# A change to a kernel

A Trainium2 kernel in raw Bass. Each change is traced through the code before it is run; then its result is given, and at the end why.

## The inputs

The reference program's inputs, by name, type and shape:

~~~text
x: float32 [8, 128, 16, 16]
L0_conv_Wq: float32 [128, 128]
L0_conv_bq: float32 [128]
L0_conv_Wk: float32 [128, 128]
L0_conv_bk: float32 [128]
L0_conv_Wv: float32 [128, 128]
L0_conv_bv: float32 [128]
L1_conv_w_in: float32 [256, 128]
L1_conv_b_in: float32 [256]
L1_conv_dw_w: float32 [224, 1, 7, 7]
L1_conv_dw_b: float32 [224]
L1_conv_pw0_w: float32 [64, 32]
L1_conv_pw0_b: float32 [64]
L1_conv_pw1_w: float32 [128, 64]
L1_conv_pw1_b: float32 [128]
L1_conv_w_out: float32 [128, 128]
L1_conv_b_out: float32 [128]
~~~

## The kernel

This version passes the check below. Parts that the changes do not touch are left out, as marked.

~~~python
from contextlib import ExitStack
# ... lines 2 to 58 stand in the diff
        out[name] = (at, at + n)
        at += n
# ... lines 61 to 66 stand in the diff
            return ctx.enter_context(nc.sbuf_tensor(name, shape, dt))
        def sem(name):
            return ctx.enter_context(nc.semaphore(name))
        x_sb = sb("x_sb", [C, B, H, W])
        x1 = sb("x1", [C, B, H, W])
        x1n = sb("x1n", [C, B, HW])
# ... lines 73 to 143 stand in the diff
        mean2 = sb("mean2", [C, B])
# ... lines 145 to 151 stand in the diff
        unread = bank[5]
        def ecol(name, rows=C):
            a, b = E_COL[name]
            return e_sb[0:rows, a:b]
        def lcol(name, rows=C):
            a, b = L_COL[name]
# ... lines 158 to 164 stand in the diff
        normed_done, qk_ps, v_ps, q_done, k_done, v_done = (
            sem("normed_done"), sem("qk_ps"), sem("v_ps"), sem("q_done"), sem("k_done"), sem("v_done"))
        score_ps, score_done, exp_done, pnorm_done = sem("score_ps"), sem("score_done"), sem("exp_done"), sem("pnorm_done")
        pT_ps, pT_done, o_ps = sem("pT_ps"), sem("pT_done"), sem("o_ps")
        ysum_done, mean2_ps, v2_done, var2_ps = sem("ysum_done"), sem("mean2_ps"), sem("v2_done"), sem("var2_ps")
# ... lines 170 to 233 stand in the diff
            for k in range(NCH):
# ... lines 235 to 268 stand in the diff
                             x1[:, first:end].rearrange("c b h w -> c b (h w)")).then_inc(stored, 16)
            sp.wait_ge(stored, 16 * 4)
        @block.gpsimd
        def _(pool):
            for n, k in enumerate(POOL_CHUNKS):
                im, half = slice(k * IPC, (k + 1) * IPC), slice(n * IPC, (n + 1) * IPC)
                pool.wait_ge(x_in[k], 16)
                xs = x_sb[:, im].rearrange("p b h w -> p (b h w)").rearrange("p (n s) -> p n s", s=2)
                nc.gpsimd.tensor_tensor(pairs[:, half], xs[:, :, 0], xs[:, :, 1], ALU.add).then_inc(pairs_done, 1)
                pool.wait_ge(pairs_done, n + 1)
# ... lines 279 to 321 stand in the diff
            for k in range(NCH):
# ... lines 323 to 338 stand in the diff
            act.wait_ge(gavg_in, 16)
            nc.scalar.activation(warm[:, 0:1], g_sb[:, 0:1], ACT.Sqrt)
            act.wait_ge(early_in, 16)
            act.wait_ge(var_ps, 1)
            nc.scalar.activation(std[:, :], psV[:, 0:B], ACT.Sqrt, bias=ecol("eps")).then_inc(std_done, 1)
            nc.scalar.activation(warm[:, 1:2], g_sb[:, 0:1], ACT.Exp)
            act.wait_ge(qk_ps, 1)
            nc.scalar.activation(q_sb[:, :], psQ[:, 0:C], ACT.Identity, bias=ecol("bq")).then_inc(q_done, 1)
            act.wait_ge(score_done, 1)
            nc.scalar.activation(probs[:, :], score[:, :], ACT.Exp, bias=nmax[:, :], accum_out=rsum[:, :]
                                 ).then_inc(exp_done, 1)
# ... lines 350 to 362 stand in the diff
            act.wait_ge(affine_done, 1)
            for b in ACT_IMAGES:
                if b // IPC in POOL_RESIDUAL:
# ... lines 366 to 409 stand in the diff
                               ).then_inc(y_done[0], 1)
        @block.vector
        def _(dve):
            steps = [0]
            def mark(ins):
                steps[0] += 1
                ins.then_inc(dve_step, 1)
                return steps[0]
            def link(ins):
                dve.wait_ge(dve_step, mark(ins))
            for k in range(NCH):
                dve.wait_ge(x_in[k], 16)
                for b in range(k * IPC, (k + 1) * IPC):
                    nc.vector.bn_stats(st[:, b, :], x_sb[:, b, :, :].rearrange("p h w -> p (h w)")
                                       ).then_inc(stats_done, 1)
            def column_sums(k):
                im = slice(k * IPC, (k + 1) * IPC)
                return nc.vector.tensor_reduce(
                    colsum[:, im], x_sb[:, im].rearrange("p b h (v s) -> p b h v s", s=S), AX_X, ALU.add)
# ... lines 429 to 431 left out
            link(nc.vector.tensor_tensor(dev[:, :, :], st[:, :, 1:6:3],
                                         psM[:, 0:B].unsqueeze(2).to_broadcast([C, B, 2]), ALU.subtract))
            link(nc.vector.tensor_tensor(dev2[:, :, :], dev[:, :, :], dev[:, :, :], ALU.mult))
            nc.vector.scalar_tensor_tensor(vpart[:, :, :], st[:, :, 2:6:3], 2.0 / HW, dev2[:, :, :],
                                           ALU.mult, ALU.add).then_inc(vpart_done, 1)
            dve.wait_ge(colsum_pool, len(POOL_CHUNKS))
            link(nc.vector.tensor_reduce(
                sums[:, 0, :, :], colsum[:, :, :, :].rearrange("p b (u s) v -> p (b u) v s", s=S), AX_X, ALU.add))
            def centre(half):
                return nc.vector.scalar_tensor_tensor(
                    centred[:, half, :, :], sums[:, half, :, :], 1.0 / H,
                    psM[:, 0:B].unsqueeze(2).to_broadcast([C, B, H]), ALU.mult, ALU.subtract)
            def normalise(half):
                nc.vector.tensor_tensor(normed[:, half, :, :], centred[:, half, :, :],
                                        a1[:, :].unsqueeze(2).to_broadcast([C, B, H]), ALU.mult
# ... lines 447 to 451 left out
            link(nc.vector.tensor_reduce(sums[:, 1, :, :], colsum[:, :, :, :], AX_X, ALU.add))
            dve.wait_ge(early_in, 16)
            dve.wait_ge(qk_ps, 2)
            nc.vector.tensor_scalar(k_sb[:, :], psK[:, 0:C], ecol("bk"), None, ALU.add).then_inc(k_done, 1)
            link(centre(1))
            dve.wait_ge(score_ps, 1)
            link(nc.vector.scalar_tensor_tensor(score[:, :], psS[:, 0:C], float(C) ** -0.5, ecol("offmask"),
                                                ALU.mult, ALU.add))
            nc.vector.tensor_reduce(nmax[:, :], score[:, :], AX_X, ALU.max, negate=True).then_inc(score_done, 1)
# ... lines 461 to 464 left out
            nc.vector.tensor_scalar(vbias[:, :], ecol("bv"), float(W), None, ALU.mult).then_inc(vbias_done, 1)
            dve.wait_ge(exp_done, 1)
            link(nc.vector.reciprocal(rinv[:, :], rsum[:, :]))
            nc.vector.tensor_scalar(pnorm[:, :], probs[:, :], rinv[:, :], None, ALU.mult).then_inc(pnorm_done, 1)
            link(nc.vector.tensor_tensor(mdiff[:, :], mdiff[:, :], mdiff[:, :], ALU.mult))
            nc.vector.scalar_tensor_tensor(m2[:, :], mdiff[:, :], HW / 4.0, m2[:, :], ALU.mult, ALU.add)
            link(nc.vector.scalar_tensor_tensor(rcen[:, :, :], msum[:, :].unsqueeze(2).to_broadcast([C, B, H]),
                                                -W / 2.0, sums[:, 1, :, :], ALU.mult, ALU.add))
            dve.wait_ge(pT_ps, 1)
            nc.vector.tensor_copy(pT[:, :], psP[:, 0:C]).then_inc(pT_done, 1)
            squared = mark(nc.vector.tensor_tensor(rcen[:, :, :], rcen[:, :, :], rcen[:, :, :], ALU.mult))
            dve.wait_ge(vbias_done, 1)
            xrow_there = mark(nc.vector.tensor_scalar(xrow[:, :, :], sums[:, 1, :, :], 1.0 / W, vbias[:, :],
                                                      ALU.mult, ALU.add))
            dve.wait_ge(dve_step, squared)
            rsq_there = mark(nc.vector.tensor_reduce(rsq[:, :], rcen[:, :, :], AX_X, ALU.add))
            dve.wait_ge(o_ps, 1)
            dve.wait_ge(dve_step, xrow_there)
            yrow_there = mark(nc.vector.scalar_tensor_tensor(
                yrow[:, :, :].rearrange("p b h -> p (b h)"), psO[:, 0:C], float(W),
                xrow[:, :, :].rearrange("p b h -> p (b h)"), ALU.mult, ALU.add))
            dve.wait_ge(dve_step, rsq_there)
            within_there = mark(nc.vector.scalar_tensor_tensor(within[:, :], rsq[:, :], -1.0 / W, m2[:, :],
                                                               ALU.mult, ALU.add))
            dve.wait_ge(dve_step, yrow_there)
            nc.vector.tensor_reduce(ysum[:, :], yrow[:, :, :], AX_X, ALU.add).then_inc(ysum_done, 1)
            nc.vector.tensor_scalar(o_sb[:, :, :].rearrange("p b h -> p (b h)"), psO[:, 0:C], ecol("bv"),
                                    float(W), ALU.add, ALU.mult).then_inc(o_done, 1)
            dve.wait_ge(dve_step, within_there)
            nc.vector.tensor_scalar(within[:, :], within[:, :], 0.0, None, ALU.max)
            dve.wait_ge(o_done, 1)
            def residual(k):
                im = slice(k * IPC, (k + 1) * IPC)
                return nc.vector.tensor_tensor(
                    x1[:, im].rearrange("p b h w -> p (b h) w"), x_sb[:, im].rearrange("p b h w -> p (b h) w"),
                    o_sb[:, im].rearrange("p b h -> p (b h)").unsqueeze(2).to_broadcast([C, IPC * H, W]), ALU.add)
            dve.wait_ge(mean2_ps, 1)
            link(nc.vector.scalar_tensor_tensor(yd[:, :, :], psM[:, 0:B].unsqueeze(2).to_broadcast([C, B, H]),
                                                -8.0 / (GN * H), yrow[:, :, :], ALU.mult, ALU.add))
            link(nc.vector.tensor_tensor(yd2[:, :, :], yd[:, :, :], yd[:, :, :], ALU.mult))
            link(nc.vector.tensor_reduce(yq[:, :], yd2[:, :, :], AX_X, ALU.add))
            nc.vector.scalar_tensor_tensor(v2[:, :], yq[:, :], float(W), within[:, :], ALU.mult, ALU.add
                                           ).then_inc(v2_done, 1)
            nc.vector.tensor_scalar(mean2[:, :], psM[:, 0:B], 8.0 / (GN * H), None, ALU.mult)
# ... lines 509 to 511 left out
            for b in range(B):
                if b // IPC in POOL_RESIDUAL:
                    dve.wait_ge(x1_pool, POOL_RESIDUAL.index(b // IPC) + 1)
                if b not in ACT_IMAGES:
                    nc.vector.tensor_scalar(x1n[:, b, :], x1[:, b, :, :].rearrange("p h w -> p (h w)"),
                                            mean2[:, b:b + 1], a2[:, b:b + 1], ALU.subtract, ALU.mult
                                            ).then_inc(x1n_dve, 1)
# ... lines 519 to 565 stand in the diff
                    ecol("pw1_b"), image(dw[2], b), ALU.add, ALU.mult).then_inc(h2_done, 1)
            dve.wait_ge(x1_biased, NCH)
            for b in range(B // 2, B):
                dve.wait_ge(out_ps, b + 1)
                nc.vector.tensor_tensor(x1[:, b], x1[:, b], last_out(b), ALU.add).then_inc(y_done[1], 1)
        @block.tensor
        def _(pe):
            mm = nc.tensor.matmul
            gavg = g_sb[:, :]
            def keep_warm(n):
                for _ in range(n):
                    mm(unread[:, 0:C], gavg, gavg, start=True, stop=True)
# ... lines 578 to 580 left out
            mm(psM[:, 0:B], gavg, st[:, :, 1], start=True, stop=False)
            mm(psM[:, 0:B], gavg, st[:, :, 4], start=False, stop=True).then_inc(mean_ps, 1)
            keep_warm(WARM[1])
            pe.wait_ge(vpart_done, 1)
            mm(psV[:, 0:B], gavg, vpart[:, :, 0], start=True, stop=False)
            mm(psV[:, 0:B], gavg, vpart[:, :, 1], start=False, stop=True).then_inc(var_ps, 1)
# ... lines 587 to 589 left out
            mm(psQ[:, 0:C], ecol("wq"), normed[:, 0, :, :], start=True, stop=True).then_inc(qk_ps, 1)
            mm(psK[:, 0:C], ecol("wk"), normed[:, 0, :, :], start=True, stop=True).then_inc(qk_ps, 1)
            pe.wait_ge(q_done, 1)
            pe.wait_ge(k_done, 1)
            mm(psS[:, 0:C], q_sb[:, :], k_sb[:, :], start=True, stop=True).then_inc(score_ps, 1)
            keep_warm(WARM[3])
            pe.wait_ge(normed_done, 2)
            mm(psVt[:, 0:C], normed[:, 1, :, :], ecol("wv"), start=True, stop=True).then_inc(v_ps, 1)
            keep_warm(WARM[4])
            pe.wait_ge(pnorm_done, 1)
            nc.tensor.transpose(psP[:, 0:C], pnorm[:, :], ecol("ident")).then_inc(pT_ps, 1)
            pe.wait_ge(pT_done, 1)
            pe.wait_ge(v_done, 1)
            mm(psO[:, 0:C], v_sb[:, :], pT[:, :], start=True, stop=True).then_inc(o_ps, 1)
            keep_warm(WARM[5])
            pe.wait_ge(ysum_done, 1)
            mm(psM[:, 0:B], gavg, ysum[:, :], start=True, stop=True).then_inc(mean2_ps, 1)
            keep_warm(WARM[6])
            pe.wait_ge(v2_done, 1)
            mm(psV[:, 0:B], gavg, v2[:, :], start=True, stop=True).then_inc(var2_ps, 1)
            keep_warm(WARM[7])
            pe.wait_ge(late_in, 16)
            for b in range(IPC):
                pe.wait_ge(x1n_dve, b + 1)
                ins = mm(bank[0][:, b * HW:(b + 1) * HW], lcol("w_in")[:, 0:C], x1n[:, b, :], start=True, stop=True)
            ins.then_inc(inA_ps, 1)
            for k in range(1, NCH):
                pe.wait_ge(x1n_dve, x1n_need[k][0])
                pe.wait_ge(x1n_act, x1n_need[k][1])
                mm(bank[k][:, :], lcol("w_in")[:, 0:C], x1n[:, k * IPC:(k + 1) * IPC, :], start=True, stop=True
                   ).then_inc(inA_ps, 1)
# ... lines 621 to 651 stand in the diff
                   start=True, stop=False)
            for b in range(B):
                pe.wait_ge(h2_done, b + 1)
                mm(last_out(b), lcol("w_out"), image(dw[2], b), start=(b >= B // 2),
                   stop=(b >= B // 2 or b % IPC == IPC - 1)).then_inc(out_ps, 1)
def kernel(**inputs):
    import numpy as np
    import concourse.bacc as bacc
    from concourse.bass_utils import run_bass_kernel_spmd
    a = {k: np.ascontiguousarray(v) for k, v in inputs.items()}
    L0 = {k[8:]: v for k, v in a.items() if k.startswith("L0_conv_")}
    L1 = {k[8:]: v for k, v in a.items() if k.startswith("L1_conv_")}
    p = np.arange(C)
    same_group = (p[:, None] // GN == p[None, :] // GN)
    same_image = (p[:, None] // H == p[None, :] // H)
    early = np.zeros((C, E_N), np.float32)
    late = np.zeros((C, L_N), np.float32)
# ... lines 669 to 702 stand in the diff
    out = nc.dram_tensor("out_0", (B, C, H, W), F32, kind="ExternalOutput").ap()
    build(nc, *args, out)
    r = run_bass_kernel_spmd(nc, [{f"in_{n}": v for n, v in arrays.items()}], core_ids=[0])
    return r.results[0]["out_0"]
~~~

## The check

Each version is built for the chip and then run in the instruction-level simulator with its race detector on. The run must end, and the outputs must be finite and agree with the reference within bounds. A version can fail by a data race, a semaphore race, a deadlock, NaN or inf, wrong values, a read of memory that it has not written, or a refusal by the build. The simulator fills memory that was never written with NaN and refuses most reads of bytes that still belong to an earlier tile.

## Change 1, to the kernel above

~~~diff
--- before.py
+++ after.py
@@ -2,57 +2,45 @@
 import concourse.bass as bass
 from concourse import mybir
 F32 = mybir.dt.float32
-F32R = mybir.dt.float32r
 ALU = mybir.AluOpType
 ACT = mybir.ActivationFunctionType
 AX_X = mybir.AxisListType.X
 C = 128
 B, H, W = 8, 16, 16
 HW = H * W
-NTOK = B * HW
 S = 4
 GN = 4
 K = 7
 PAD = K // 2
-GC = C // H
-PITCH = W + PAD
-ROW = 160
 BW = B * W
 CH = 512
-NCH = NTOK // CH
+NCH = 4
 IPC = CH // HW
-QUAD = 4
 EPS = 1e-5
+OFF_BLOCK = -1e30
 POOL_CHUNKS = (0, 1, 3)
-POOL_RESIDUAL_AT = 3
 POOL_RESIDUAL = (1, 2, 3)
 ACT_IMAGES = (3, 5, 7)
 WARM = (6, 2, 6, 5, 2, 3, 3, 5)
-DVE_BLOCKS = [(0, c) for c in range(5, GC)] + [(3, c) for c in range(6)]
-POOL_BLOCKS = [(q, c) for q in (1, 2) for c in range(GC)]
-ACT_BLOCKS = [(0, c) for c in range(5)] + [(3, c) for c in range(6, GC)] + [(q, c) for q in (4, 5) for c in range(GC)]
-ACT_HEAD = 5
-COUT = 16
-H0_TWICE_AT = 9
-H0_HI_AT, PW0_AFTER, P0_AT, H1_HI_AT = 6, 14, 15, 17
-ROWS = IPC * H + (IPC - 1) * PAD
-STACK = PAD + (ROWS + 2 * PAD) * PITCH
-OFF_BLOCK = -1e30
 DIMS = (C // 4, C // 2, C)
-DVE_CH = 32
-DVE_AT = DIMS[2] - DVE_CH
-MOVED_BY_DVE = (0, 1)
-ACCS = 2
-PARTS = ((0, 0, 4, 0, 32), (1, 0, 4, 0, 64), (1, 32, 4, 1, 0), (2, 0, DVE_AT // GC, 1, 32))
-GROUPS = [(part, j) for part in PARTS for j in range(part[2])]
-G0 = [[part[0] for part, _ in GROUPS].index(s) for s in range(3)]
-NGR = [[part[0] for part, _ in GROUPS].count(s) for s in range(3)]
-NG = sum(NGR)
-NQ = NG // QUAD
-EARLY = [("wq", C), ("wk", C), ("wv", C), ("ident", C), ("offmask", C), ("blk", GC),
+T = 4
+CPT = C // (T * H)
+SIDE = C // T
+GCH = T * CPT
+RCH = T * GCH
+ROUNDS = [(s, n) for s in range(3) for n in range(DIMS[s] // RCH)]
+NR = len(ROUNDS)
+NG = NR * T
+SETS = 8 // T
+TAP_ORDER = (3, 0, 1, 2, 4, 5, 6)
+ROUNDS_OF = [[r for r, (s, _) in enumerate(ROUNDS) if s == st] for st in range(3)]
+PW0_AFTER = 4
+H0_AFTER = 3
+POOL_BACK = 4
+EARLY = [("wq", C), ("wk", C), ("wv", C), ("ident", C), ("offmask", C),
          ("bq", 1), ("bk", 1), ("bv", 1), ("b_inA", 1), ("b_inB", 1), ("pw0_b", 1), ("pw1_b", 1),
          ("b_out", 1), ("eps", 1), ("dw_b", NG)]
-LATE = [("dve_taps", K * K), ("dve_bias", 1), ("w_in", 2 * C), ("pw0", DIMS[1]), ("pw1", C), ("w_out", C)]
+LATE = [("w_in", 2 * C), ("pw0", DIMS[1]), ("pw1", C), ("w_out", C)]
 def columns(layout):
     at, out = 0, {}
     for name, n in layout:
@@ -61,6 +49,10 @@
     return out, at
 E_COL, E_N = columns(EARLY)
 L_COL, L_N = columns(LATE)
+def in_place(n, j, i, c):
+    return n * RCH + j + T * (CPT * i + c)
+def out_place(n, i, j, c):
+    return n * RCH + i + T * (CPT * j + c)
 def build(nc, x, gavg, early, late, taps, out):
     with ExitStack() as ctx:
         def sb(name, shape, dt=F32):
@@ -73,71 +65,47 @@
         g_sb = sb("g_sb", [C, C])
         e_sb = sb("e_sb", [C, E_N])
         l_sb = sb("l_sb", [C, L_N])
-        taps_sb = sb("taps_sb", [C, NG, K, H])
-        toep = sb("toep", [C, NG, K, GC, H])
-        abcA = sb("abcA", [C, H, ROW])
-        abcB = sb("abcB", [C, H, ROW])
-        cin = sb("cin", [C, NG, ROW])
-        cout = x1n[:, :, :].rearrange("p b n -> p (b n)").rearrange("p (g n) -> p g n", n=BW)
-        dw = [sb("dw0", [C, H, BW]),
-              x_sb[:, :, :, :].rearrange("p b h w -> p (b h w)").rearrange("p (h n) -> p h n", h=H),
-              sb("dw2", [C, H, BW])]
-        abcU = sb("abcU", [C, NCH, STACK])
-        stack = sb("stack", [C, STACK])
-        acc = sb("acc", [C, ACCS, ROWS, W])
-        summed = sb("summed", [C, IPC, HW])
-        p0 = abcA[:, :, :].rearrange("p h r -> p (h r)")[0:DIMS[1], 0:NTOK].rearrange("p (k h n) -> p k h n", k=NCH, h=H)
-        dwU = abcU[:, :, :].rearrange("p k n -> p (k n)")[:, 0:NTOK].rearrange(
-            "p (b h w) -> p b h w", b=B, h=H)
-        parts = sb("parts", [C, H, BW], F32R)
-        parts0 = parts[:, :, :].rearrange("p h n -> p (h n)").rearrange("p (k n) -> p k n", k=NCH)
-        pw0_parts = sb("pw0_parts", [C, DIMS[1]], F32R)
-        pw1_hi, pw1_lo = (sb(n, [2 * DIMS[1], C], F32R) for n in ("pw1_hi", "pw1_lo"))
-        room = [[t[:, :, :].rearrange("p h n -> p (h n)"), 0] for t in (dw[0], dw[2])]
-        def tmp(*shape):
-            n = 1
-            for d in shape:
-                n *= d
-            r = next(r for r in room if r[1] + n <= NTOK)
-            at, r[1] = r[1], r[1] + n
-            names = "abc"[:len(shape)]
-            dims = {m: d for m, d in zip(names, shape)}
-            return r[0][:, at:at + n].rearrange(f"p ({' '.join(names)}) -> p {' '.join(names)}", **dims)
+        toep = sb("toep", [C, NR, T, K, SIDE])
+        abcA = sb("abcA", [C, H, BW])
+        abcB = sb("abcB", [C, H, BW])
+        cin = sb("cin", [C, NG, BW])
+        cout = sb("cout", [C, NG, BW])
+        dw = [sb("dw0", [C, H, BW]), sb("dw1", [C, H, BW]), sb("dw2", [C, H, BW])]
         st = sb("st", [C, B, 6])
-        colsum = tmp(B, H, S)
-        sums = tmp(2, B, H)
-        pairs = tmp(len(POOL_CHUNKS) * IPC, HW // 2)
+        colsum = sb("colsum", [C, B, H, S])
+        sums = sb("sums", [C, 2, B, H])
+        pairs = sb("pairs", [C, len(POOL_CHUNKS) * IPC, HW // 2])
         dev = sb("dev", [C, B, 2])
         dev2 = sb("dev2", [C, B, 2])
         vpart = sb("vpart", [C, B, 2])
         std = sb("std", [C, B])
         warm = sb("warm", [C, 3])
         a1 = sb("a1", [C, B])
-        centred = tmp(2, B, H)
-        normed = tmp(2, B, H)
-        q_sb = tmp(C)
-        k_sb = tmp(C)
-        v_sb = tmp(C)
-        score = tmp(C)
+        centred = sb("centred", [C, 2, B, H])
+        normed = sb("normed", [C, 2, B, H])
+        q_sb = sb("q_sb", [C, C])
+        k_sb = sb("k_sb", [C, C])
+        v_sb = sb("v_sb", [C, C])
+        score = sb("score", [C, C])
         nmax = sb("nmax", [C, 1])
-        probs = tmp(C)
+        probs = sb("probs", [C, C])
         rsum = sb("rsum", [C, 1])
         rinv = sb("rinv", [C, 1])
-        pnorm = tmp(C)
-        pT = tmp(C)
-        o_sb = tmp(B, H)
+        pnorm = sb("pnorm", [C, C])
+        pT = sb("pT", [C, C])
+        o_sb = sb("o_sb", [C, B, H])
         mdiff = sb("mdiff", [C, B])
         msum = sb("msum", [C, B])
         m2 = sb("m2", [C, B])
-        rcen = tmp(B, H)
+        rcen = sb("rcen", [C, B, H])
         rsq = sb("rsq", [C, B])
         within = sb("within", [C, B])
         vbias = sb("vbias", [C, 1])
-        xrow = tmp(B, H)
-        yrow = tmp(B, H)
+        xrow = sb("xrow", [C, B, H])
+        yrow = sb("yrow", [C, B, H])
         ysum = sb("ysum", [C, B])
-        yd = tmp(B, H)
-        yd2 = tmp(B, H)
+        yd = sb("yd", [C, B, H])
+        yd2 = sb("yd2", [C, B, H])
         yq = sb("yq", [C, B])
         v2 = sb("v2", [C, B])
         std2 = sb("std2", [C, B])
@@ -145,7 +113,6 @@
         a2 = sb("a2", [C, B])
         b2 = sb("b2", [C, B])
         bank = [ctx.enter_context(nc.psum_tensor(f"bank{i}", [C, CH], F32)) for i in range(8)]
-        conv_bank = [bank[4], bank[5], bank[6]]
         psM, psV = bank[6], bank[7]
         psQ, psK, psVt, psS = bank[0], bank[1], bank[2], bank[3]
         psP, psO = bank[4], bank[0]
@@ -158,7 +125,7 @@
             return l_sb[0:rows, a:b]
         x_in = [sem(f"x_in{i}") for i in range(NCH)]
         gavg_in, early_in, late_in = sem("gavg_in"), sem("early_in"), sem("late_in")
-        taps_in = [sem(f"taps_in{i}") for i in range(3)]
+        taps_in = [sem(f"taps_in{r}") for r in range(NR)]
         pairs_done, colsum_pool = sem("pairs_done"), sem("colsum_pool")
         stats_done, mean_ps, vpart_done, var_ps = sem("stats_done"), sem("mean_ps"), sem("vpart_done"), sem("var_ps")
         std_done, std2_done = sem("std_done"), sem("std2_done")
@@ -170,64 +137,55 @@
         affine_done, vbias_done = sem("affine_done"), sem("vbias_done")
         x1n_dve, x1n_act = sem("x1n_dve"), sem("x1n_act")
         inA_ps, inB_ps, inA_done, inB_done = sem("inA_ps"), sem("inB_ps"), sem("inA_done"), sem("inB_done")
-        toep_dve, toep_pool, toep_act = sem("toep_dve"), sem("toep_pool"), sem("toep_act")
-        inU_done, stack_in, tap_step, stack_done, stack_back = (
-            sem("inU_done"), sem("stack_in"), sem("tap_step"), sem("stack_done"), sem("stack_back"))
-        moved_dve, moved_act = sem("moved_dve"), sem("moved_act")
-        h0_twice = [sem("h0_twice_01"), sem("h0_twice_23")]
-        p0_done, h1_hi_done, h1_lo_done = sem("p0_done"), sem("h1_hi_done"), sem("h1_lo_done")
-        pw_hi_done, pw_lo_done = sem("pw_hi_done"), sem("pw_lo_done")
-        h0_hi_done, h0_lo_done = sem("h0_hi_done"), sem("h0_lo_done")
-        o_done, x1_pool, x1_biased = sem("o_done"), sem("x1_pool"), sem("x1_biased")
         cin_in = [sem(f"cin_in{g}") for g in range(NG)]
-        conv_ps, conv_done = sem("conv_ps"), sem("conv_done")
+        conv_ps, conv_act, conv_dve = sem("conv_ps"), sem("conv_act"), sem("conv_dve")
         dw_in = [sem(f"dw_in{i}") for i in range(3)]
         h0_done, pw0_ps, h1_done, pw1_ps, h2_done, out_ps = (
             sem("h0_done"), sem("pw0_ps"), sem("h1_done"), sem("pw1_ps"), sem("h2_done"), sem("out_ps"))
+        o_done, x1_pool, x1_biased = sem("o_done"), sem("x1_pool"), sem("x1_biased")
         y_done = [sem("y_act"), sem("y_dve")]
         stored = sem("stored")
         dve_step = sem("dve_step")
-        pads_done = sem("pads_done")
         x1n_need = []
         for k in range(NCH):
             upto = range((k + 1) * IPC)
             x1n_need.append((len([b for b in upto if b not in ACT_IMAGES]), len([b for b in upto if b in ACT_IMAGES])))
-        def inner(t):
-            return t[:, :, PAD:PAD + B * PITCH].rearrange("p h (b s) -> p b h s", s=PITCH)[:, :, :, 0:W]
         def pair(t, k):
             return t[:, :, k * IPC * W:(k + 1) * IPC * W]
-        def channels(tile, first, g):
-            (_, _, n, _, _), j = GROUPS[g]
-            return tile[first + j:first + j + n * (GC - 1) + 1:n, :, :]
-        def send_back(queue, g):
-            stage, first = GROUPS[g][0][0:2]
-            queue.dma_start(channels(dw[stage], first, g), cout[:, g % COUT, :]).then_inc(dw_in[stage], 16)
         def image(t, b):
             return t[:, :, b * W:(b + 1) * W]
+        def by_image(t, k):
+            return pair(t, k).rearrange("p h (b w) -> p b h w", w=W)
         def last_out(b):
             i, at = ((4 + b // IPC, b % IPC * HW) if b < B // 2 else ((6, 7, 0, 1)[b - B // 2], 0))
             return bank[i][:, at:at + HW].rearrange("p (h w) -> p h w", h=H)
-        def move_back(copy, k, done):
-            copy(pair(dw[2][DVE_AT:C], k).rearrange("p h (b w) -> p b h w", w=W),
-                 dwU[DVE_AT:C, k * IPC:(k + 1) * IPC]).then_inc(done, 1)
-        def parts_of(k, s):
-            return parts0[:, k].rearrange("p (h n) -> p h n", h=H) if s == 0 else pair(parts, k)
-        def take_first_bits(k, s):
-            return nc.scalar.copy(parts_of(k, s)[0:DIMS[s]], pair(dw[s][0:DIMS[s]], k))
-        def take_last_bits(k, s):
-            return nc.gpsimd.tensor_tensor(parts_of(k, s)[DIMS[s]:2 * DIMS[s]], pair(dw[s][0:DIMS[s]], k),
-                                           parts_of(k, s)[0:DIMS[s]].bitcast(F32), ALU.subtract)
-        def cout_free(eng, g):
-            if g >= COUT:
-                s = GROUPS[g - COUT][0][0]
-                eng.wait_ge(dw_in[s], 16 * NGR[s])
-        def wait_matrices(eng, q):
-            for blocks, done in ((DVE_BLOCKS, toep_dve), (POOL_BLOCKS, toep_pool), (ACT_BLOCKS, toep_act)):
-                if any(b[0] == q for b in blocks):
-                    eng.wait_ge(done, 1 + max(i for i, b in enumerate(blocks) if b[0] == q))
-        def matrices_at(q, c):
-            at = slice(q * QUAD, (q + 1) * QUAD)
-            return toep[:, at, :, c, :], taps_sb[:, at], ecol("blk")[:, c:c + 1]
+        def pw0_bank(k):
+            return bank[4 + k]
+        def conv_bank(r, i):
+            return bank[r % SETS * T + i]
+        ACT_BANKS, DVE_BANKS = range(T // 2), range(T // 2, T)
+        PER = T // 2
+        def source(r, j):
+            s, n = ROUNDS[r]
+            tile, first = ((abcA, DIMS[0]), (abcA, 2 * DIMS[0]), (abcB, 0))[s]
+            at = first + in_place(n, j, 0, 0)
+            return tile[at:at + T * (GCH - 1) + 1:T]
+        def target(r, i):
+            s, n = ROUNDS[r]
+            at = out_place(n, i, 0, 0)
+            return dw[s][at:at + T * (GCH - 1) + 1:T]
+        def wait_evicted(eng, r, i):
+            if i in ACT_BANKS:
+                eng.wait_ge(conv_act, r * PER + i + 1)
+            else:
+                eng.wait_ge(conv_dve, r * PER + i - PER + 1)
+        def send_back(eng, r, i):
+            wait_evicted(eng, r, i)
+            eng.dma_start(target(r, i), cout[:, r * T + i, :]).then_inc(dw_in[ROUNDS[r][0]], 16)
+        def conv_bias(r, i):
+            at = E_COL["dw_b"][0] + r * T + i
+            return e_sb[:, at:at + 1]
+        BACK = [16 * T * len(ROUNDS_OF[s]) for s in range(3)]
         block = ctx.enter_context(nc.Block())
         @block.sync
         def _(sp):
@@ -235,34 +193,18 @@
                 sp.dma_start(x_sb[:, k * IPC:(k + 1) * IPC, :, :].rearrange("c b h w -> c b (h w)"),
                              x[k * IPC:(k + 1) * IPC].rearrange("b c h w -> c b (h w)")).then_inc(x_in[k], 16)
             sp.dma_start(e_sb[:, :], early).then_inc(early_in, 16)
-            for s in range(3):
-                sp.dma_start(taps_sb[:, G0[s]:G0[s] + NGR[s]], taps[:, G0[s]:G0[s] + NGR[s]]).then_inc(taps_in[s], 16)
             sp.dma_start(l_sb[:, :], late).then_inc(late_in, 16)
-            sp.wait_ge(pads_done, 1)
-            def send_stack(k):
-                sp.wait_ge(inU_done, k + 1)
-                sp.dma_start(stack[k:k + NCH * (DVE_CH - 1) + 1:NCH, :], abcU[DVE_AT:C, k, :]).then_inc(stack_in, 16)
-            for k in range(NCH - 1):
-                send_stack(k)
-            for g in range(NG):
-                tile, first = GROUPS[g][0][3:5]
-                sp.wait_ge((inA_done, inB_done)[tile], NCH)
-                sp.dma_start(cin[:, g, :], channels((abcA, abcB)[tile], first, g)).then_inc(cin_in[g], 16)
-                if g == 0:
-                    send_stack(NCH - 1)
-            for g in range(G0[1], NG):
-                if g == NG - 2:
-                    sp.wait_ge(stack_done, 1)
-                    sp.dma_start(dwU[DVE_AT:C].rearrange("p b h w -> p (b h w)"),
-                                 summed[:, :, :].rearrange("p b n -> p (b n)")).then_inc(stack_back, 16)
-                sp.wait_ge(conv_done, g + 1)
-                send_back(sp, g)
-                if g - H0_TWICE_AT in range(NCH // 2):
-                    n = g - H0_TWICE_AT
-                    sp.wait_ge(h0_lo_done, 2 * n + 2)
-                    sp.dma_start(parts0[C // 2:C, 2 * n:2 * n + 2].bitcast(F32),
-                                 parts0[0:C // 2, 2 * n:2 * n + 2].bitcast(F32)
-                                 ).then_inc(h0_twice[n], 16)
+            for r in range(NR):
+                sp.dma_start(toep[:, r], taps[:, r]).then_inc(taps_in[r], 16)
+            for r in range(NR):
+                sp.wait_ge(inA_done if ROUNDS[r][0] < 2 else inB_done, NCH)
+                for j in range(T):
+                    sp.dma_start(cin[:, r * T + j, :], source(r, j)).then_inc(cin_in[r * T + j], 16)
+            for r in range(POOL_BACK, NR - 1):
+                for i in range(T):
+                    send_back(sp, r, i)
+            for i in ACT_BANKS:
+                send_back(sp, NR - 1, i)
             for first, end, done, n in [(0, 2, 0, 1), (2, 4, 0, 2), (4, 6, 1, 2), (6, 8, 1, 4)]:
                 sp.wait_ge(y_done[done], n)
                 sp.dma_start(out[first:end].rearrange("b c h w -> c b (h w)"),
@@ -279,43 +221,14 @@
                 ps = pairs[:, half].rearrange("p b n -> p (b n)").rearrange("p (n s) -> p n s", s=2)
                 nc.gpsimd.tensor_tensor(colsum[:, im].rearrange("p b h v -> p (b h v)"), ps[:, :, 0], ps[:, :, 1],
                                         ALU.add).then_inc(colsum_pool, 1)
-            nc.gpsimd.memset(abcA[:, :, :], 0.0)
-            nc.gpsimd.memset(abcB[:, :, :], 0.0)
-            nc.gpsimd.memset(abcU[:, :, :], 0.0).then_inc(pads_done, 1)
+            pool.wait_ge(o_done, 1)
+            for k in POOL_RESIDUAL:
+                im = slice(k * IPC, (k + 1) * IPC)
+                nc.gpsimd.tensor_tensor(
+                    x1[:, im].rearrange("p b h w -> p (b h) w"), x_sb[:, im].rearrange("p b h w -> p (b h) w"),
+                    o_sb[:, im].rearrange("p b h -> p (b h)").unsqueeze(2).to_broadcast([C, IPC * H, W]),
+                    ALU.add).then_inc(x1_pool, 1)
             pool.wait_ge(early_in, 16)
-            for n, (q, c) in enumerate(POOL_BLOCKS):
-                if n == POOL_RESIDUAL_AT:
-                    pool.wait_ge(o_done, 1)
-                    for k in POOL_RESIDUAL:
-                        im = slice(k * IPC, (k + 1) * IPC)
-                        nc.gpsimd.tensor_tensor(
-                            x1[:, im].rearrange("p b h w -> p (b h) w"), x_sb[:, im].rearrange("p b h w -> p (b h) w"),
-                            o_sb[:, im].rearrange("p b h -> p (b h)").unsqueeze(2).to_broadcast([C, IPC * H, W]),
-                            ALU.add).then_inc(x1_pool, 1)
-                pool.wait_ge(taps_in[1], 16)
-                block_at, taps_at, mask = matrices_at(q, c)
-                nc.gpsimd.tensor_scalar(block_at, taps_at, mask, 1.0, ALU.mult, ALU.mult).then_inc(toep_pool, 1)
-            pool.wait_ge(pw_hi_done, 2)
-            pool.wait_ge(toep_pool, len(POOL_BLOCKS))
-            nc.gpsimd.tensor_tensor(pw0_parts[C // 2:C, :], lcol("pw0", C // 2), pw0_parts[0:C // 2, :].bitcast(F32),
-                                    ALU.subtract).then_inc(pw_lo_done, 1)
-            pool.wait_ge(pw_lo_done, 1)
-            nc.gpsimd.tensor_tensor(pw1_lo[:, :], lcol("pw1"), pw1_hi[:, :].bitcast(F32), ALU.subtract
-                                    ).then_inc(pw_lo_done, 1)
-            for g in range(G0[1]):
-                pool.wait_ge(conv_done, g + 1)
-                send_back(pool, g)
-            pool.wait_ge(dw_in[0], 16 * NGR[0])
-            pool.wait_ge(inA_done, NCH)
-            for k in range(NCH):
-                at = pair(dw[0][0:DIMS[0]], k).rearrange("p h (b w) -> p b h w", w=W)
-                nc.gpsimd.tensor_tensor(at, inner(abcA)[0:DIMS[0], k * IPC:(k + 1) * IPC], at, ALU.mult
-                                        ).then_inc(h0_done, 1)
-            pool.wait_ge(h0_done, NCH)
-            for k in range(NCH):
-                pool.wait_ge(h0_hi_done, k + 1)
-                take_last_bits(k, 0).then_inc(h0_lo_done, 1)
-            pool.wait_ge(h0_lo_done, NCH)
             pool.wait_ge(x1n_dve, B - len(ACT_IMAGES))
             pool.wait_ge(x1n_act, len(ACT_IMAGES))
             pool.wait_ge(x1_pool, len(POOL_RESIDUAL))
@@ -323,16 +236,9 @@
                 im = slice(k * IPC, (k + 1) * IPC)
                 nc.gpsimd.tensor_scalar(x1[:, im], x1[:, im], ecol("b_out"), 1.0, ALU.add, ALU.mult
                                         ).then_inc(x1_biased, 1)
-            pool.wait_ge(x1_biased, NCH)
-            pool.wait_ge(dw_in[1], 16 * NGR[1])
-            for k in range(NCH):
-                pool.wait_ge(p0_done, k + 1)
-                at = pair(dw[1][0:DIMS[1]], k)
-                nc.gpsimd.tensor_tensor(at, p0[:, k], at, ALU.mult).then_inc(h1_done, 1)
-            pool.wait_ge(h1_done, NCH)
-            for k in range(NCH):
-                pool.wait_ge(h1_hi_done, k + 1)
-                take_last_bits(k, 1).then_inc(h1_lo_done, 1)
+            for r in range(POOL_BACK):
+                for i in range(T):
+                    send_back(pool, r, i)
         @block.scalar
         def _(act):
             act.dma_start(g_sb[:, :], gavg).then_inc(gavg_in, 16)
@@ -350,13 +256,6 @@
             act.wait_ge(v_ps, 1)
             nc.scalar.copy(v_sb[:, :], psVt[:, 0:C]).then_inc(v_done, 1)
             nc.scalar.activation(warm[:, 2:3], g_sb[:, 0:1], ACT.Sqrt)
-            act.wait_ge(taps_in[2], 16)
-            todo = list(ACT_BLOCKS)
-            def next_matrices():
-                block_at, taps_at, mask = matrices_at(*todo.pop(0))
-                nc.scalar.activation(block_at, taps_at, ACT.Copy, scale=mask).then_inc(toep_act, 1)
-            for _ in range(ACT_HEAD):
-                next_matrices()
             act.wait_ge(var2_ps, 1)
             nc.scalar.activation(std2[:, :], psV[:, 0:B], ACT.Sqrt, bias=ecol("eps"), scale=8.0 / (GN * HW)
                                  ).then_inc(std2_done, 1)
@@ -366,44 +265,21 @@
                     act.wait_ge(x1_pool, POOL_RESIDUAL.index(b // IPC) + 1)
                 nc.scalar.activation(x1n[:, b, :], x1[:, b, :, :].rearrange("p h w -> p (h w)"), ACT.Identity,
                                      bias=b2[:, b:b + 1], scale=a2[:, b:b + 1]).then_inc(x1n_act, 1)
-            act.wait_ge(pads_done, 1)
             for k in range(NCH):
                 act.wait_ge(inA_ps, k + 1)
-                nc.scalar.activation(inner(abcA)[0:DVE_AT, k * IPC:(k + 1) * IPC],
-                                     bank[k][0:DVE_AT, :].rearrange("p (b h w) -> p b h w", b=IPC, h=H),
-                                     ACT.Identity, bias=ecol("b_inA", DVE_AT)).then_inc(inA_done, 1)
+                nc.scalar.activation(by_image(abcA, k), bank[k][:, :].rearrange("p (b h w) -> p b h w", b=IPC, h=H),
+                                     ACT.Identity, bias=ecol("b_inA")).then_inc(inA_done, 1)
             for k in range(NCH):
                 act.wait_ge(inB_ps, k + 1)
-                nc.scalar.activation(inner(abcB)[:, k * IPC:(k + 1) * IPC],
-                                     bank[4 + k][:, :].rearrange("p (b h w) -> p b h w", b=IPC, h=H),
+                nc.scalar.activation(by_image(abcB, k), bank[4 + k][:, :].rearrange("p (b h w) -> p b h w", b=IPC, h=H),
                                      ACT.Identity, bias=ecol("b_inB")).then_inc(inB_done, 1)
-            nc.scalar.copy(pw0_parts[0:C // 2, :], lcol("pw0", C // 2)).then_inc(pw_hi_done, 1)
-            nc.scalar.copy(pw1_hi[:, :], lcol("pw1")).then_inc(pw_hi_done, 1)
-            act.wait_ge(inB_ps, NCH)
-            for g in range(NG):
-                cout_free(act, g)
-                act.wait_ge(conv_ps, g + 1)
-                nc.scalar.activation(cout[:, g % COUT, :], conv_bank[g % 3][:, 0:BW], ACT.Identity,
-                                     bias=ecol("dw_b")[:, g:g + 1]).then_inc(conv_done, 1)
-                if todo:
-                    next_matrices()
-                if g - H0_HI_AT in range(NCH):
-                    k = g - H0_HI_AT
-                    act.wait_ge(h0_done, k + 1)
-                    take_first_bits(k, 0).then_inc(h0_hi_done, 1)
-                if g - P0_AT in range(NCH // 2):
-                    for k in (2 * (g - P0_AT), 2 * (g - P0_AT) + 1):
-                        act.wait_ge(pw0_ps, k + 1)
-                        nc.scalar.activation(p0[:, k], bank[k][0:DIMS[1], :].rearrange("p (h n) -> p h n", h=H),
-                                             ACT.Identity, bias=ecol("pw0_b", DIMS[1])).then_inc(p0_done, 1)
-                if g - H1_HI_AT in range(NCH):
-                    k = g - H1_HI_AT
-                    act.wait_ge(h1_done, k + 1)
-                    take_first_bits(k, 1).then_inc(h1_hi_done, 1)
-            act.wait_ge(stack_back, 16)
-            for k in range(NCH):
-                if k not in MOVED_BY_DVE:
-                    move_back(nc.scalar.copy, k, moved_act)
+            for r in range(NR):
+                for i in ACT_BANKS:
+                    act.wait_ge(conv_ps, r * T + i + 1)
+                    nc.scalar.activation(cout[:, r * T + i, :], conv_bank(r, i)[:, 0:BW], ACT.Identity,
+                                         bias=conv_bias(r, i)).then_inc(conv_act, 1)
+            for i in DVE_BANKS:
+                send_back(act, NR - 1, i)
             for k in range(NCH // 2):
                 act.wait_ge(out_ps, (k + 1) * IPC)
                 nc.scalar.copy(x1[:, k * IPC:(k + 1) * IPC].rearrange("p b h w -> p (b h w)"), bank[4 + k][:, :]
@@ -519,47 +395,31 @@
                 if b == 0:
                     nc.vector.scalar_tensor_tensor(b2[:, :], psM[:, 0:B], -8.0 / (GN * H), a2[:, :],
                                                    ALU.mult, ALU.mult).then_inc(affine_done, 1)
-            dve.wait_ge(pads_done, 1)
             for k in range(NCH):
                 dve.wait_ge(inA_ps, k + 1)
-                at = abcU[DVE_AT:C, k, PAD + PAD * PITCH:PAD + PAD * PITCH + W]
-                at = bass.AP(at.tensor, at.offset, [at.ap[0], [(H + PAD) * PITCH, IPC], [PITCH, H], [1, W]])
-                nc.vector.tensor_scalar(at, bank[k][DVE_AT:C, :].rearrange("p (b h w) -> p b h w", b=IPC, h=H),
-                                        ecol("b_inA")[DVE_AT:C], None, ALU.add).then_inc(inU_done, 1)
-            for q, c in DVE_BLOCKS:
-                dve.wait_ge(taps_in[0 if q == 0 else 2], 16)
-                block_at, taps_at, mask = matrices_at(q, c)
-                nc.vector.tensor_scalar(block_at, taps_at, mask, None, ALU.mult).then_inc(toep_dve, 1)
-            dve.wait_ge(late_in, 16)
-            dve.wait_ge(stack_in, NCH * 16)
-            for n in range(K * K):
-                at = stack[:, n // K * PITCH + n % K:n // K * PITCH + n % K + 1]
-                src = bass.AP(at.tensor, at.offset, [at.ap[0], [PITCH, ROWS], [1, W]])
-                dst = acc[:, n % ACCS, :, :]
-                tap = lcol("dve_taps")[:, n:n + 1]
-                if n == 0:
-                    ins = nc.vector.tensor_scalar(dst, src, tap, lcol("dve_bias"), ALU.mult, ALU.add)
-                elif n < ACCS:
-                    ins = nc.vector.tensor_scalar(dst, src, tap, None, ALU.mult)
-                else:
-                    if (n - ACCS) % (ACCS - 1) == 0:
-                        dve.wait_ge(tap_step, n - 1)
-                    ins = nc.vector.scalar_tensor_tensor(dst, src, tap, dst, ALU.mult, ALU.add)
-                ins.then_inc(tap_step, 1)
-            dve.wait_ge(tap_step, K * K)
-            halves = []
-            for n in range(ACCS):
-                at = acc[:, n, 0, :]
-                halves.append(bass.AP(at.tensor, at.offset, [at.ap[0], [(H + PAD) * W, IPC], [1, HW]]))
-            nc.vector.tensor_tensor(summed[:, :, :], halves[0], halves[1], ALU.add).then_inc(stack_done, 1)
-            dve.wait_ge(stack_back, 16)
-            for k in MOVED_BY_DVE:
-                move_back(nc.vector.tensor_copy, k, moved_dve)
-            dve.wait_ge(dw_in[2], 16 * NGR[2])
-            dve.wait_ge(moved_dve, len(MOVED_BY_DVE))
+            def evict(r):
+                for i in DVE_BANKS:
+                    dve.wait_ge(conv_ps, r * T + i + 1)
+                    nc.vector.tensor_scalar(cout[:, r * T + i, :], conv_bank(r, i)[:, 0:BW], conv_bias(r, i), None,
+                                            ALU.add).then_inc(conv_dve, 1)
+            for r in range(NR):
+                evict(r)
+                if r == H0_AFTER:
+                    dve.wait_ge(inA_done, NCH)
+                    dve.wait_ge(dw_in[0], BACK[0])
+                    for k in range(NCH):
+                        at = pair(dw[0][0:DIMS[0]], k)
+                        nc.vector.tensor_tensor(at, pair(abcA[0:DIMS[0]], k), at, ALU.mult).then_inc(h0_done, 1)
+                if r == PW0_AFTER:
+                    dve.wait_ge(dw_in[1], BACK[1])
+                    for k in range(NCH):
+                        dve.wait_ge(pw0_ps, k + 1)
+                        at = pair(dw[1][0:DIMS[1]], k)
+                        nc.vector.scalar_tensor_tensor(
+                            at, pw0_bank(k)[0:DIMS[1], :].rearrange("p (h n) -> p h n", h=H), ecol("pw0_b", DIMS[1]),
+                            at, ALU.add, ALU.mult).then_inc(h1_done, 1)
+            dve.wait_ge(dw_in[2], BACK[2])
             for b in range(B):
-                if b // IPC not in MOVED_BY_DVE:
-                    dve.wait_ge(moved_act, NCH - len(MOVED_BY_DVE))
                 dve.wait_ge(pw1_ps, b // IPC + 1)
                 nc.vector.scalar_tensor_tensor(
                     image(dw[2], b), image(bank[b // IPC][:, :].rearrange("p (h n) -> p h n", h=H), b % IPC),
@@ -621,31 +481,46 @@
             for k in range(NCH):
                 mm(bank[4 + k][:, :], lcol("w_in")[:, C:2 * C], x1n[:, k * IPC:(k + 1) * IPC, :],
                    start=True, stop=True).then_inc(inB_ps, 1)
-            for g in range(NG):
-                pe.wait_ge(cin_in[g], 16)
-                if g % QUAD == 0:
-                    wait_matrices(pe, g // QUAD)
-                if g < 3:
-                    pe.wait_ge(inB_done, g + 1)
-                else:
-                    pe.wait_ge(conv_done, g - 2)
-                for kx in range(K):
-                    rows = cin[:, g, 0:ROW - ROW % PITCH].rearrange("p (b s) -> p b s", s=PITCH)
-                    src = bass.AP(rows.tensor, rows.offset + kx, [rows.ap[0], [PITCH, B], [1, W]])
-                    last = mm(conv_bank[g % 3][:, 0:BW], toep[:, g, kx, :, :], src,
-                              start=(kx == 0), stop=(kx == K - 1))
-                last.then_inc(conv_ps, 1)
-                if g == PW0_AFTER:
-                    pe.wait_ge(pw_lo_done, 2)
+            for r in range(NR):
+                pe.wait_ge(taps_in[r], 16)
+                for j in range(T):
+                    pe.wait_ge(cin_in[r * T + j], 16)
+                if r == 0:
+                    pe.wait_ge(inA_done, NCH)
+                elif r == 1:
+                    pe.wait_ge(inB_done, NCH)
+                if r >= SETS:
+                    wait_evicted(pe, r - SETS, ACT_BANKS[-1])
+                    wait_evicted(pe, r - SETS, DVE_BANKS[-1])
+                if r == PW0_AFTER + 2:
+                    pe.wait_ge(h1_done, NCH)
+                for kx in TAP_ORDER:
+                    lo, hi = max(0, PAD - kx), min(W, W + PAD - kx)
+                    for j in range(T):
+                        for i in range(T):
+                            rows = slice(i * SIDE, (i + 1) * SIDE)
+                            src = cin[rows, r * T + j, :].rearrange("p (b w) -> p b w", w=W)[:, :, lo + kx - PAD:hi + kx - PAD]
+                            dst = conv_bank(r, i)[j * SIDE:(j + 1) * SIDE, 0:BW].rearrange("p (b w) -> p b w", w=W)[:, :, lo:hi]
+                            ins = mm(dst, toep[rows, r, j, kx, :], src, start=(kx == TAP_ORDER[0]),
+                                     stop=(kx == TAP_ORDER[-1]))
+                            if kx == TAP_ORDER[-1] and j == T - 1:
+                                ins.then_inc(conv_ps, 1)
+                if r == PW0_AFTER:
+                    wait_evicted(pe, r - 1, ACT_BANKS[-1])
+                    wait_evicted(pe, r - 1, DVE_BANKS[-1])
                     for k in range(NCH):
-                        pe.wait_ge(h0_twice[k // 2], 16)
-                        mm(bank[k][0:DIMS[1], :], pw0_parts[:, :], parts0[:, k], start=True, stop=True
-                           ).then_inc(pw0_ps, 1)
-            for k in range(NCH):
-                pe.wait_ge(h1_lo_done, k + 1)
-                mm(bank[k][:, :], pw1_lo[:, :], pair(parts, k), start=True, stop=False)
-                mm(bank[k][:, :], pw1_hi[:, :], pair(parts, k), start=False, stop=True).then_inc(pw1_ps, 1)
-            pe.wait_ge(conv_done, NG)
+                        pe.wait_ge(h0_done, k + 1)
+                        mm(pw0_bank(k)[0:DIMS[1], :], lcol("pw0", DIMS[0]), pair(dw[0][0:DIMS[0]], k),
+                           start=True, stop=True).then_inc(pw0_ps, 1)
+            for k in range(NCH):
+                if k == 0:
+                    wait_evicted(pe, NR - 2, ACT_BANKS[-1])
+                    wait_evicted(pe, NR - 2, DVE_BANKS[-1])
+                pe.wait_ge(h1_done, k + 1)
+                mm(bank[k][:, :], lcol("pw1", DIMS[1]), pair(dw[1][0:DIMS[1]], k), start=True, stop=True
+                   ).then_inc(pw1_ps, 1)
+            wait_evicted(pe, NR - 1, ACT_BANKS[-1])
+            wait_evicted(pe, NR - 1, DVE_BANKS[-1])
             pe.wait_ge(x1_biased, NCH)
             for k in range(NCH // 2):
                 mm(bank[4 + k][:, :], ecol("ident"), x1[:, k * IPC:(k + 1) * IPC].rearrange("p b h w -> p (b h w)"),
@@ -669,34 +544,38 @@
     def put(pack, cols, name, block):
         lo, hi = cols[name]
         pack[:block.shape[0], lo:lo + block.shape[1]] = block
+    back = [np.zeros(d, np.int64) for d in DIMS]
+    taps = np.zeros((T, CPT, H, NR, T, K, CPT, H), np.float32)
+    first = np.cumsum((0,) + DIMS)
+    for r, (s, n) in enumerate(ROUNDS):
+        for i in range(T):
+            for j in range(T):
+                for c in range(CPT):
+                    chan = in_place(n, j, i, c)
+                    back[s][out_place(n, i, j, c)] = chan
+                    w = L1["dw_w"][first[s] + chan, 0]
+                    rows = slice(j * SIDE + c * H, j * SIDE + (c + 1) * H)
+                    early[rows, E_COL["dw_b"][0] + r * T + i] = L1["dw_b"][first[s] + chan]
+                    for row_out in range(H):
+                        for row_in in range(max(0, row_out - PAD), min(H, row_out + PAD + 1)):
+                            taps[i, c, row_in, r, j, :, c, row_out] = w[row_in - row_out + PAD]
+    taps = taps.reshape(C, NR, T, K, SIDE)
+    in_order = np.concatenate([back[0], np.arange(DIMS[0], 2 * C)])
+    w_in, b_in = L1["w_in"][in_order], L1["b_in"][in_order]
+    pw0_w, pw0_b = L1["pw0_w"][back[1]][:, back[0]], L1["pw0_b"][back[1]]
+    pw1_w, pw1_b = L1["pw1_w"][back[2]][:, back[1]], L1["pw1_b"][back[2]]
+    w_out = L1["w_out"][:, back[2]]
     gavg = np.where(same_group, np.float32(1 / 8), np.float32(0))
     put(early, E_COL, "eps", np.full((C, 1), EPS, np.float32))
     put(early, E_COL, "ident", np.eye(C, dtype=np.float32))
     put(early, E_COL, "offmask", np.where(same_image, np.float32(0), np.float32(OFF_BLOCK)))
-    put(early, E_COL, "blk", (p[:, None] // H == np.arange(GC)[None, :]).astype(np.float32))
-    in_order = np.concatenate([np.arange(0, DVE_AT), np.arange(2 * C - DVE_CH, 2 * C),
-                               np.arange(DVE_AT, 2 * C - DVE_CH)])
-    w_in, b_in = L1["w_in"][in_order], L1["b_in"][in_order]
     for name, w in (("wq", L0["Wq"]), ("wk", L0["Wk"]), ("wv", L0["Wv"])):
         put(early, E_COL, name, w.T)
     for name, v in (("bq", L0["bq"]), ("bk", L0["bk"]), ("bv", L0["bv"]), ("b_inA", b_in[:C]),
-                    ("b_inB", b_in[C:]), ("pw0_b", L1["pw0_b"]), ("pw1_b", L1["pw1_b"]),
-                    ("b_out", L1["b_out"])):
+                    ("b_inB", b_in[C:]), ("pw0_b", pw0_b), ("pw1_b", pw1_b), ("b_out", L1["b_out"])):
         put(early, E_COL, name, v[:, None])
-    for name, w in (("w_in", w_in), ("pw0", np.concatenate([L1["pw0_w"]] * 2, axis=1)), ("pw1", np.concatenate([L1["pw1_w"]] * 2, axis=1)), ("w_out", L1["w_out"])):
+    for name, w in (("w_in", w_in), ("pw0", pw0_w), ("pw1", pw1_w), ("w_out", w_out)):
         put(late, L_COL, name, w.T)
-    lo = E_COL["dw_b"][0]
-    taps = np.zeros((GC, H, NG, K, H), np.float32)
-    for g, ((stage, first, n, _, _), j) in enumerate(GROUPS):
-        chan = sum(DIMS[:stage]) + first + j + n * np.arange(GC)
-        early[:, lo + g] = np.repeat(L1["dw_b"][chan], H)
-        for row_out in range(H):
-            for row_in in range(max(0, row_out - PAD), min(H, row_out + PAD + 1)):
-                taps[:, row_in, g, :, row_out] = L1["dw_w"][chan, 0, row_in - row_out + PAD, :]
-    taps = taps.reshape(C, NG, K, H)
-    first = sum(DIMS[:2]) + DVE_AT
-    put(late, L_COL, "dve_taps", np.repeat(L1["dw_w"][first:first + DVE_CH, 0].reshape(DVE_CH, K * K), NCH, axis=0))
-    put(late, L_COL, "dve_bias", np.repeat(L1["dw_b"][first:first + DVE_CH, None], NCH, axis=0))
     arrays = {"x": a["x"], "gavg": gavg, "early": early, "late": late, "taps": taps}
     nc = bacc.Bacc("TRN2", target_bir_lowering=False, num_devices=1)
     args = [nc.dram_tensor(f"in_{n}", v.shape, F32, kind="ExternalInput").ap() for n, v in arrays.items()]
~~~

### Trace

1. Hunks in order.
   - Constants: `T = 4`, `ROUNDS`, `SETS`, `PW0_AFTER = 4`, `H0_AFTER = 3`, `POOL_BACK = 4`; the old group tables, `blk` and the DVE taps go.
   - Buffers: `toep` comes whole from DRAM; `abcA`, `abcB`, `cin`, `cout` lose their padding; `dw[1]` and all temporaries get their own tensors.
   - Semaphores: `conv_act`/`conv_dve` replace `conv_done`; `taps_in` is per round.
   - Helpers: `source`, `target`, `conv_bank`, `pw0_bank`, `wait_evicted`, `send_back`.
   - SP and Pool: new load and send-back order; Pool loses the matrix building and bit splitting.
   - ACT and DVE: evictions split two banks each; h0 and h1 move to DVE.
   - PE: 32x32 conv tiles, pw0 after round 4, pw1 at the end.
   - Host: permuted weights and block taps.

2. Sizes. `CPT = 128 // 64 = 2`, `SIDE = 32`, `GCH = 8`, `RCH = 32`. `DIMS = (32, 64, 128)` gives 1, 2 and 4 rounds, so `ROUNDS` has stage 0 at r=0, stage 1 at r=1,2 and stage 2 at r=3..6. `NR = 7`, `NG = 28`, `SETS = 2`. `toep` is 7·4·7·32·4 = 25088 bytes; `cin` and `cout` are 14336 each; `abcA`, `abcB`, three `dw` and three x tensors are 8192 each. The sum is well under 208 KiB.

3. Do the permutations agree? `source(r, j)` takes channels `n*32 + j + 4*(2i+c)`, landing in `cin` partition `32i+16c+h`. The matmul with `rows` i writes partitions `j*SIDE` of bank i. `target(r, i)` stores at `n*32 + i + 4*(2j+c)`, and `back[s][out_place(n, i, j, c)] = in_place(n, j, i, c)` records it. Taps are indexed by i on input and by j on the free axis, and the bias lands on rows `j*SIDE + c*H`, column `r*T+i`. `w_in` is permuted by `back[0]`, and the later weights by the matching `back`. Consistent.

4. Are the tile positions and accumulation legal? Row tile i always has its own bank, `r % SETS * T + i`, so different row tiles never share a bank. Within bank i, the four j fill separate 32-partition quadrants. `TAP_ORDER[0]` is 3, where `lo, hi = 0, 16`: `start=True` covers every column. The Trainium skill on PSUM says a first matmul clears the bits of the bank in the quadrants written; quadrant j belongs only to group j, so the partial-width taps then accumulate correctly. Starts at 0/32/64/96 are allowed tile positions.

5. Are the reads of `cin`, `toep` and `cout` fed? SP issues `cin` loads after `inA_done >= 4` (rounds 0..2) or `inB_done >= 4` (rounds 3..6). PE waits `taps_in[r]` and four `cin_in` semaphores at 16, each owned by one DMA. `cout` has 28 slots, none reused. Each `send_back` waits its eviction count: for r=3, i=2, `conv_dve >= 3*2+2-2+1 = 7`, the seventh DVE eviction. Pool sends rounds 0..3, SP rounds 4 and 5 and banks 0,1 of round 6, and ACT banks 2,3: 28 in all. `BACK` is 64, 128, 256, full totals. Closed.

6. Can h0 and h1 deadlock? DVE does evict(0..3), then waits `dw_in[0] >= 64`, which Pool supplies from round 0 after its bias work. h0 releases pw0. DVE then does evict(4), waits `dw_in[1] >= 128` (Pool rounds 1 and 2) and reads `pw0_bank(k)`. No cycle appears, since evict(4) needs only round 4's matmuls, issued before pw0.

7. PSUM reuse, round by round. Round r writes banks 0-3 when even, 4-7 when odd.
   - r=0 waits `inA_done >= 4` for banks 0-3; r=1 waits `inB_done >= 4` for banks 4-7.
   - r=2 waits `wait_evicted(pe, 0, 1)` and `(0, 3)`; r=3 waits round 1's; r=4 waits round 2's. `conv_act` and `conv_dve` are each counted by one engine in order, so these hold.

8. pw0. After round 4's taps, PE waits round 3's evictions, then `h0_done`, and writes `bank[4 + k]`, k=0..3. Round 3 was odd, so banks 4-7 are free at that point. Next, DVE reads those banks:
   `at, pw0_bank(k)[0:DIMS[1], :]... ALU.mult).then_inc(h1_done, 1)`.

9. Which round next writes banks 4-7, and does it wait for `h1_done`? Round 5: `5 % 2 * 4 = 4`, so banks 4..7. Its waits are `taps_in[5]`, `cin_in[20..23]`, and `wait_evicted` for round 3, giving `conv_act >= 8` and `conv_dve >= 8`, already met before pw0. The `h1_done` wait reads `if r == PW0_AFTER + 2`, that is r=6, which writes banks 0-3. So at r=5 PE passes from the four pw0 matmuls straight to the taps of round 5.

10. Does any other edge order them? `conv_dve >= 8` is incremented by evict(3), ahead of the h1 reads in DVE's program. The `cin_in` loads depend on `inB_done` only. `taps_in[5]` is an input load. None comes from an instruction after h1. The first conv matmul of round 5, `mm(conv_bank(5, 0)[0:32, 0:128], ..., start=True)`, writes bank 4 partitions 0-31, columns 0-127, which h1 for k=0 reads over partitions 0-63, columns 0-511. PE write and DVE read are unordered, in the same bank and quadrant. The Trainium skill on PSUM says hardware does not arbitrate such a pair and raises a collision, with readers getting wrong data.

11. pw1. PE waits `wait_evicted(pe, NR - 2, ...)`, round 5, then `h1_done`, and writes `bank[k]`, k=0..3. Round 6 is even, so banks 0-3 hold its conv results, whose evictions are waited for only afterwards by `wait_evicted(pe, NR - 1, ...)`. ACT reads banks 0,1 and DVE banks 2,3 for round 6 with no order against pw1. A second unordered pair of the same kind.

12. Other places, briefly. The final identity matmuls write banks 4 and 5 after round 6's wait, with round 5 already evicted. The late `last_out` banks 6, 7, 0, 1 have per-image `h2_done` waits; image b=6 writes bank 0 after DVE has read images 0 and 1. These close.

13. Weighing. Layout, taps, counts and space close. Two PSUM overwrites stay open, round 5 over pw0's banks and pw1 over round 6's. The first is met earliest and no schedule orders it; wrong values would be a consequence, but the race detector should name the unordered PE write and DVE read first. The forecast is a data race in PSUM banks 4-7.

Verdict before the run: it fails with a data race (chance of passing: 4 in 100).

### Result

The version failed with a semaphore race.

~~~text
SemaphoreRace: SP (I-101) increments semaphore 180:dw_in2 from 64 to 80 and is not ordered after Pool (I-1400)'s wait for it >= 64, which can be met by Pool (I-180) (incremented it to 16), Pool (I-182) (incremented it to 32), Pool (I-184) (incremented it to 48), Pool (I-186) (incremented it to 64) and also by Pool (I-182) (incremented it to 32), Pool (I-184) (incremented it to 48), Pool (I-186) (incremented it to 64) and this update: on hardware the wait may pass after either.
~~~

## Trying a fix

The message sets SP's DMA, taking dw_in2 from 64 to 80, against a Pool wait for >= 64. `POOL_BACK = 4` gives Pool round 3, four stage-2 DMAs or 64; SP sends rounds 4 and 5 on the same semaphore, ordered after neither. Four completions, some of them SP's, can meet the wait. No printed Pool line waits on it, so the wait is likely the block's closing one for Pool's own DMAs. The changed `send_back` picks the semaphore by stage alone, where each stage had one sender before. Pool's sends need a semaphore apart from the other queues'; the fix gives each sender its own, and DVE must then wait for all three. The slip recurs with ACT's sends in round 6. Separately, steps 9 and 11 hold: the waits guarding round 5 and pw1 name the wrong round, and are mended too.

~~~diff
--- before.py
+++ after.py
@@ -141,4 +141,5 @@
         conv_ps, conv_act, conv_dve = sem("conv_ps"), sem("conv_act"), sem("conv_dve")
         dw_in = [sem(f"dw_in{i}") for i in range(3)]
+        back_sp, back_act = sem("back_sp"), sem("back_act")
         h0_done, pw0_ps, h1_done, pw1_ps, h2_done, out_ps = (
             sem("h0_done"), sem("pw0_ps"), sem("h1_done"), sem("pw1_ps"), sem("h2_done"), sem("out_ps"))
@@ -180,11 +181,13 @@
             else:
                 eng.wait_ge(conv_dve, r * PER + i - PER + 1)
-        def send_back(eng, r, i):
+        def send_back(eng, r, i, done):
             wait_evicted(eng, r, i)
-            eng.dma_start(target(r, i), cout[:, r * T + i, :]).then_inc(dw_in[ROUNDS[r][0]], 16)
+            eng.dma_start(target(r, i), cout[:, r * T + i, :]).then_inc(done, 16)
         def conv_bias(r, i):
             at = E_COL["dw_b"][0] + r * T + i
             return e_sb[:, at:at + 1]
-        BACK = [16 * T * len(ROUNDS_OF[s]) for s in range(3)]
+        BACK = [16 * T * len([r for r in ROUNDS_OF[s] if r < POOL_BACK]) for s in range(3)]
+        BACK_SP = 16 * (T * (NR - 1 - POOL_BACK) + len(ACT_BANKS))
+        BACK_ACT = 16 * len(DVE_BANKS)
         block = ctx.enter_context(nc.Block())
         @block.sync
@@ -203,7 +206,7 @@
             for r in range(POOL_BACK, NR - 1):
                 for i in range(T):
-                    send_back(sp, r, i)
+                    send_back(sp, r, i, back_sp)
             for i in ACT_BANKS:
-                send_back(sp, NR - 1, i)
+                send_back(sp, NR - 1, i, back_sp)
             for first, end, done, n in [(0, 2, 0, 1), (2, 4, 0, 2), (4, 6, 1, 2), (6, 8, 1, 4)]:
                 sp.wait_ge(y_done[done], n)
@@ -239,5 +242,5 @@
             for r in range(POOL_BACK):
                 for i in range(T):
-                    send_back(pool, r, i)
+                    send_back(pool, r, i, dw_in[ROUNDS[r][0]])
         @block.scalar
         def _(act):
@@ -280,5 +283,5 @@
                                          bias=conv_bias(r, i)).then_inc(conv_act, 1)
             for i in DVE_BANKS:
-                send_back(act, NR - 1, i)
+                send_back(act, NR - 1, i, back_act)
             for k in range(NCH // 2):
                 act.wait_ge(out_ps, (k + 1) * IPC)
@@ -420,4 +423,6 @@
                             at, ALU.add, ALU.mult).then_inc(h1_done, 1)
             dve.wait_ge(dw_in[2], BACK[2])
+            dve.wait_ge(back_sp, BACK_SP)
+            dve.wait_ge(back_act, BACK_ACT)
             for b in range(B):
                 dve.wait_ge(pw1_ps, b // IPC + 1)
@@ -493,5 +498,5 @@
                     wait_evicted(pe, r - SETS, ACT_BANKS[-1])
                     wait_evicted(pe, r - SETS, DVE_BANKS[-1])
-                if r == PW0_AFTER + 2:
+                if r == PW0_AFTER + 1:
                     pe.wait_ge(h1_done, NCH)
                 for kx in TAP_ORDER:
@@ -515,6 +520,6 @@
             for k in range(NCH):
                 if k == 0:
-                    wait_evicted(pe, NR - 2, ACT_BANKS[-1])
-                    wait_evicted(pe, NR - 2, DVE_BANKS[-1])
+                    wait_evicted(pe, NR - 1, ACT_BANKS[-1])
+                    wait_evicted(pe, NR - 1, DVE_BANKS[-1])
                 pe.wait_ge(h1_done, k + 1)
                 mm(bank[k][:, :], lcol("pw1", DIMS[1]), pair(dw[1][0:DIMS[1]], k), start=True, stop=True
~~~

Stage 2 now counts 64 from Pool, 160 from SP and 32 from ACT, the same 16 DMAs, and each semaphore has one sender and only full-count waits. Round 5 waits for all h1 reads and pw1 for round 6's evictions; DVE reaches both without needing the held matmuls, so no cycle appears. Two semaphores are added where many were dropped. The remaining risk is a fault in the layout or tiling that the first report hid. Chance of passing: 82 in 100.

The patched version passed the check.

The run confirms that one sender per semaphore removes the reported semaphore race; the patched version was not run on a chip. The patch cures the fault and keeps the split over queues. The two PSUM hunks rest on the code, since no run tested them alone. They give up the overlap of round 5's taps with h1 and of pw1 with round 6's evictions. PE's last `wait_evicted(pe, NR - 1, ...)` pair now repeats the one ahead of pw1.

## Why change 1 failed

The deciding rule lies behind the message: a DMA's increment that a wait for other DMAs on the same semaphore did not count must be ordered after the wait, or after the increments that it counted. Before the change, Pool sent stage 0 and SP stages 1 and 2, so each `dw_in` had one queue's DMAs.

The Trainium skill on DMA says two in-flight DMAs sharing a semaphore can let a wait pass before data landed, so the early pass is real on a chip. DVE waits the total, `BACK[2]` = 256, which no mixture reaches early. What Pool's wait guards is not printed, so harm is unclear.

The trace in hindsight. Step 5 had the place in hand: "Pool sends rounds 0..3, SP rounds 4 and 5 and banks 0,1 of round 6, and ACT banks 2,3: 28 in all." Of the `dw_in` semaphores it checked only that the totals reach `BACK`; it did not ask which queues share one, and so its "Closed" was wrong.

Steps 9 to 11 remain right by the code. The message reports neither overwrite, and no run tested either alone. The patched version closes both: PE waits for `h1_done` at round 5, and for round 6's evictions ahead of pw1. Step 13 was wrong to say that the counts close and to expect the detector to name the PSUM overwrites first. Step 1 also errs in a small point: `cout` had no padding to lose, since it was a view of `x1n` with rows of `BW`.

To carry over. When a change splits DMAs over issuing queues, list for each completion semaphore the queues that increment it, and check not only the final total but any smaller count a queue may wait for on its own DMAs.
